# Per-batch split of the activations into high and low float32r halves: source of the high half, and the semaphores and schedule around it

A Trainium2 kernel in raw Bass, reviewed for correctness before it was run.

## The reference

~~~python
import numpy as np
import jax
import jax.numpy as jnp
def _softmax(x, axis=-1):
    return jax.nn.softmax(x, axis=axis)
def _gelu(x):
    return jax.nn.gelu(x, approximate=True)
def _silu(x):
    return jax.nn.silu(x)
def _sigmoid(x):
    return jax.nn.sigmoid(x)
def _layernorm(x, axis=-1, eps=1e-05):
    m = jnp.mean(x, axis=axis, keepdims=True)
    v = jnp.var(x, axis=axis, keepdims=True)
    return (x - m) / jnp.sqrt(v + eps)
def _scatter_add(tgt, idx, src, axis=0):
    return tgt.at[idx].add(src)
def _segment_sum(src, seg, n):
    return jax.ops.segment_sum(src, seg, n)
kernel_name = 'mk_adaln_ffn_d2_seqx_r4_f29fa9'
def setup_inputs(seed: int=0):
    np.random.seed(seed)
    _w = jnp.asarray
    def _rec_inputs():
        import jax
        import jax.numpy as jnp
        _rk = jax.random.key(seed)
        x = -7.109e-05 + 0.9999 * jax.random.normal(jax.random.fold_in(_rk, 1), (8, 256, 1024), jnp.float32)
        _lenS = 256 - jax.random.randint(jax.random.fold_in(_rk, 7), (8,), 0, max(1, 256 // 4) + 1, jnp.int32)
        _lenS2 = 256 - jax.random.randint(jax.random.fold_in(_rk, 8), (8,), 0, max(1, 256 // 4) + 1, jnp.int32)
        condB_thresholds = jax.random.uniform(jax.random.fold_in(_rk, 11), (8,), jnp.float32, 0.0, 1.82799)
        condB_deltas = jax.random.uniform(jax.random.fold_in(_rk, 12), (8,), jnp.float32, 0.0, 0.0232459)
        condB_zeropoints = jax.random.uniform(jax.random.fold_in(_rk, 13), (8,), jnp.float32, 0.0, 243)
        itok_B_0_2 = jax.random.randint(jax.random.fold_in(_rk, 14), (8,), 0, 3, jnp.int32)
        return (x, condB_thresholds, condB_deltas, condB_zeropoints, itok_B_0_2)
    x, condB_thresholds, condB_deltas, condB_zeropoints, itok_B_0_2 = _rec_inputs()
    def _L0_cond_setup():
        import jax, jax.numpy as jnp
        import numpy as np
        N_LEVELS = 64
        key = jax.random.key(seed)
        k1, k2, k3, k4 = jax.random.split(key, 4)
        x = jax.random.normal(k1, (4, 1024, 1024), dtype=jnp.float32)
        G = 4
        thresholds = jnp.sort(jax.random.uniform(k2, (G,), minval=0.2, maxval=3.0))[::-1].astype(jnp.float32)
        deltas = (jax.random.uniform(k3, (G,)) * 0.02 + 0.005).astype(jnp.float32)
        zero_points = jnp.round(jax.random.uniform(k4, (G,)) * (N_LEVELS - 1)).astype(jnp.float32)
        return {'x': x, 'thresholds': thresholds, 'deltas': deltas, 'zero_points': zero_points}
    _L0_cond_all = _L0_cond_setup()
    _L0_cond_in = {k: v for k, v in _L0_cond_all.items() if k in ()}
    del _L0_cond_all
    def _L0_ffn_setup():
        import jax, jax.numpy as jnp
        import numpy as np
        LORA_SCALE = 16.0 / jnp.sqrt(16.0)
        TOP_K = 2
        key = jax.random.key(seed)
        k1, k2, k3, k4 = jax.random.split(key, 4)
        B_, S, D, O, E, R = (4, 512, 1024, 1024, 4, 16)
        x = jax.random.normal(k1, (B_, S, D), dtype=jnp.float32)
        router_w = jax.random.normal(k2, (E, D), dtype=jnp.float32) * 0.02
        A = jax.random.normal(k3, (E, R, D), dtype=jnp.float32) * 0.02
        B = jax.random.normal(k4, (O,), dtype=jnp.float32)
        B = jax.random.normal(k4, (E, O, R), dtype=jnp.float32) * 0.02
        return {'x': x, 'router_w': router_w, 'A': A, 'B': B}
    _L0_ffn_all = _L0_ffn_setup()
    _L0_ffn_in = {k: v for k, v in _L0_ffn_all.items() if k in ('router_w', 'A', 'B')}
    del _L0_ffn_all
    def _L1_cond_setup():
        import jax, jax.numpy as jnp
        import numpy as np
        B, S, D_IN, D_OUT = (4, 512, 1024, 1024)
        R, NUM_LABELERS = (32, 5)
        LORA_SCALING = 16 / 32
        key = jax.random.key(seed)
        k1, k2, k3, k4, k5 = jax.random.split(key, 5)
        x = jax.random.normal(k1, (B, S, D_IN), dtype=jnp.float32)
        labeler_index = jax.random.randint(k2, (B,), 0, NUM_LABELERS, dtype=jnp.int64)
        W = jax.random.normal(k3, (D_OUT, D_IN), dtype=jnp.float32) * 0.02
        lora_A = jax.random.normal(k4, (NUM_LABELERS, D_IN, R), dtype=jnp.float32) * 0.02
        lora_B_w = jax.random.normal(k5, (D_OUT, R), dtype=jnp.float32) * 0.02
        return {'x': x, 'labeler_index': labeler_index, 'W': W, 'lora_A': lora_A, 'lora_B_w': lora_B_w}
    _L1_cond_all = _L1_cond_setup()
    _L1_cond_in = {k: v for k, v in _L1_cond_all.items() if k in ('W', 'lora_A', 'lora_B_w')}
    del _L1_cond_all
    def _L1_ffn_setup():
        import jax, jax.numpy as jnp
        import numpy as np
        B, T, D_IN, D_OUT = (8, 512, 1024, 1024)
        N_LORAS, RANK = (16, 32)
        SCALING = 1.0
        key = jax.random.key(seed)
        ks = jax.random.split(key, 8)
        std = 1.0 / D_IN ** 0.5
        x = jax.random.normal(ks[0], (B, T, D_IN), dtype=jnp.float32)
        idx = jax.random.randint(ks[1], (B,), 0, N_LORAS)
        gate = jax.nn.one_hot(idx, N_LORAS, dtype=jnp.float32)
        kernel = jax.random.normal(ks[2], (D_IN, D_OUT), dtype=jnp.float32) * std
        bias = jnp.zeros((D_OUT,), dtype=jnp.float32)
        lora_A = jax.random.normal(ks[3], (N_LORAS, RANK, D_IN), dtype=jnp.float32) * std
        lora_B = jax.random.normal(ks[4], (N_LORAS, D_OUT, RANK), dtype=jnp.float32) * 0.01
        lora_A_shared = jax.random.normal(ks[5], (RANK, D_IN), dtype=jnp.float32) * std
        lora_B_shared = jax.random.normal(ks[6], (D_OUT, RANK), dtype=jnp.float32) * 0.01
        return {'x': x, 'gate': gate, 'kernel': kernel, 'bias': bias, 'lora_A': lora_A, 'lora_B': lora_B, 'lora_A_shared': lora_A_shared, 'lora_B_shared': lora_B_shared}
    _L1_ffn_all = _L1_ffn_setup()
    _L1_ffn_in = {k: v for k, v in _L1_ffn_all.items() if k in ('gate', 'kernel', 'bias', 'lora_A', 'lora_B', 'lora_A_shared', 'lora_B_shared')}
    del _L1_ffn_all
    return {'x': x, 'condB_thresholds': condB_thresholds, 'condB_deltas': condB_deltas, 'condB_zeropoints': condB_zeropoints, 'itok_B_0_2': itok_B_0_2, 'L0_ffn_router_w': _L0_ffn_in['router_w'], 'L0_ffn_A': _L0_ffn_in['A'], 'L0_ffn_B': _L0_ffn_in['B'], 'L1_cond_W': _L1_cond_in['W'], 'L1_cond_lora_A': _L1_cond_in['lora_A'], 'L1_cond_lora_B_w': _L1_cond_in['lora_B_w'], 'L1_ffn_gate': _L1_ffn_in['gate'], 'L1_ffn_kernel': _L1_ffn_in['kernel'], 'L1_ffn_bias': _L1_ffn_in['bias'], 'L1_ffn_lora_A': _L1_ffn_in['lora_A'], 'L1_ffn_lora_B': _L1_ffn_in['lora_B'], 'L1_ffn_lora_A_shared': _L1_ffn_in['lora_A_shared'], 'L1_ffn_lora_B_shared': _L1_ffn_in['lora_B_shared']}
def reference(x, condB_thresholds, condB_deltas, condB_zeropoints, itok_B_0_2, L0_ffn_router_w, L0_ffn_A, L0_ffn_B, L1_cond_W, L1_cond_lora_A, L1_cond_lora_B_w, L1_ffn_gate, L1_ffn_kernel, L1_ffn_bias, L1_ffn_lora_A, L1_ffn_lora_B, L1_ffn_lora_A_shared, L1_ffn_lora_B_shared):
    import jax
    import jax.numpy as jnp
    def _L0_cond_ref(x, thresholds, deltas, zero_points):
        import jax, jax.numpy as jnp
        import numpy as np
        N_LEVELS = 64
        G = thresholds.shape[0]
        gi = jnp.sum(jnp.abs(x)[..., None] <= thresholds, axis=-1)
        idx = jnp.minimum(gi, G - 1)
        d = deltas[idx]
        zp = zero_points[idx]
        x_quant = jnp.clip(jnp.round(x / d) + zp, 0, N_LEVELS - 1)
        x_dequant = (x_quant - zp) * d
        return jnp.where(gi == G, jnp.float32(0), x_dequant)
    def _L0_ffn_ref(x, router_w, A, B):
        import jax, jax.numpy as jnp
        import numpy as np
        LORA_SCALE = 16.0 / jnp.sqrt(16.0)
        TOP_K = 2
        D = x.shape[-1]
        flat = x.reshape(-1, D)
        logits = flat @ router_w.T
        topk_vals, topk_idx = jax.lax.top_k(logits, TOP_K)
        sparse = jnp.full_like(logits, -jnp.inf)
        rows = jnp.arange(logits.shape[0])[:, None]
        sparse = sparse.at[rows, topk_idx].set(topk_vals)
        gates = jax.nn.softmax(sparse, axis=-1)
        mid = jnp.einsum('tf,erf->ter', flat, A)
        all_deltas = jnp.einsum('ter,eor->teo', mid, B) * LORA_SCALE
        delta = jnp.einsum('te,teo->to', gates, all_deltas)
        return delta.reshape(*x.shape[:-1], -1)
    def _L1_cond_ref(x, labeler_index, W, lora_A, lora_B_w):
        import jax, jax.numpy as jnp
        import numpy as np
        B, S, D_IN, D_OUT = (4, 512, 1024, 1024)
        R, NUM_LABELERS = (32, 5)
        LORA_SCALING = 16 / 32
        base = jnp.einsum('bsi,oi->bso', x, W)
        labelers_A = lora_A[labeler_index]
        low = jnp.einsum('bsi,bir->bsr', x, labelers_A)
        delta = jnp.einsum('bsr,or->bso', low, lora_B_w) * LORA_SCALING
        return base + delta
    def _L1_ffn_ref(x, gate, kernel, bias, lora_A, lora_B, lora_A_shared, lora_B_shared):
        import jax, jax.numpy as jnp
        import numpy as np
        B, T, D_IN, D_OUT = (8, 512, 1024, 1024)
        N_LORAS, RANK = (16, 32)
        SCALING = 1.0
        base_out = jnp.matmul(x, kernel) + bias
        b = gate.shape[0]
        x_flat = x.reshape(b, -1, x.shape[-1])
        A_eff = jnp.einsum('bn,nri->bri', gate, lora_A)
        B_eff = jnp.einsum('bn,nor->bor', gate, lora_B)
        Ax = jnp.einsum('bri,bti->btr', A_eff, x_flat)
        delta_flat = jnp.einsum('bor,btr->bto', B_eff, Ax)
        Ax_s = jnp.einsum('ri,bti->btr', lora_A_shared, x_flat)
        delta_flat = delta_flat + jnp.einsum('or,btr->bto', lora_B_shared, Ax_s)
        delta = delta_flat.reshape(x.shape[:-1] + (kernel.shape[-1],))
        return base_out + (SCALING * delta).astype(base_out.dtype)
    x = x + _L0_ffn_ref(_L0_cond_ref(x, condB_thresholds, condB_deltas, condB_zeropoints), L0_ffn_router_w, L0_ffn_A, L0_ffn_B)
    x = x + _L1_ffn_ref(_L1_cond_ref(x, itok_B_0_2, L1_cond_W, L1_cond_lora_A, L1_cond_lora_B_w), L1_ffn_gate, L1_ffn_kernel, L1_ffn_bias, L1_ffn_lora_A, L1_ffn_lora_B, L1_ffn_lora_A_shared, L1_ffn_lora_B_shared)
    return x
_drawn_inputs = setup_inputs
def setup_inputs(seed=0):
    import zlib
    import numpy as np
    out = dict(_drawn_inputs(seed))
    spreads = {'L1_ffn_bias': (0.0, 0.1)}
    factors = {'L1_cond_lora_A': 2.748,
     'L1_cond_lora_B_w': 2.745,
     'L1_ffn_lora_A': 2.753,
     'L1_ffn_lora_B': 2.755,
     'L1_ffn_lora_A_shared': 2.772,
     'L1_ffn_lora_B_shared': 2.782}
    for name, (base, spread) in spreads.items():
        noise = np.random.default_rng([zlib.crc32(name.encode()), seed]).standard_normal(out[name].shape)
        drawn = base * np.exp(spread * noise) if base else spread * noise
        out[name] = jnp.asarray(drawn.astype(out[name].dtype))
    for name, factor in factors.items():
        out[name] = (out[name] * factor).astype(out[name].dtype)
    return out
~~~

## The kernel before

This version passed the check below.

Parts that the change does not touch are left out, as marked.

~~~python
import numpy as np
import concourse.bass as bass
from concourse import mybir
F32 = mybir.dt.float32
F32R = mybir.dt.float32r
I16 = mybir.dt.int16
I32 = mybir.dt.int32
U8 = mybir.dt.uint8
ALU = mybir.AluOpType
ACT = mybir.ActivationFunctionType
AX = mybir.AxisListType.X
P = 128
BATCH = 8
TOK = 256
TT = TOK // P
D = 1024
KT = D // P
G = 8
E, R0 = 4, 16
ER = E * R0
RT = ER + E
R = 32
NL = 16
RG = P // NL
NG = R // RG
LAB = 5
HALF = D // 2
HALVES = 2
STEPS = HALVES * KT
BG = P // R
LEVELS = 63.0
TOP_K = 2.0
ZSLOTS = 4
KPARTS = 4
WARM, WARMUPS = 256, 7
LORA0 = 4.0
LORA1 = 0.5
def build(nc, a, out_t, itok):
# ... lines 39 to 55 left out
    xq, _ = place("xq", [P, 2, KT, TOK], F32)
    xs, xs_at = place("xs", [P, KT, TOK], F32)
    ost, ost_at = place("ost", [P, TT, D], F32)
    x_hi, x_hi_at = place("x_hi", [P, 2, KT, TOK], F32R)
    x_lo, x_lo_at = place("x_lo", [P, 2, KT, TOK], F32R)
    ub, ub_at = place("ub", [P, 2, KT, 2 * R], F32)
    tb, tb_at = place("tb", [P, 2, D], F32)
# ... lines 63 to 115 left out
    t_dram = nc.dram_tensor("t_dram", (R, BATCH, D), F32).ap()
    u_dram = nc.dram_tensor("u_dram", (BATCH, P, KT, R), F32).ap()
    bank = [nc.alloc_psum_tensor(f"bank{i}", [P, HALF], F32)[:] for i in range(8)]
# ... lines 119 to 122 left out
    tbank = [midbank, zbank]
    ubank = [(obank[3] if i == 1 else sbank[0])[:, 0:BATCH * R] for i in range(KT)]
    kbank = [[kfirst[o % len(kfirst)] for o in range(KT)], [zbank if o == KT - 2 else sbank[1] for o in range(KT)]]
    mgbank = midbank[:, HALF // 2:HALF]
    sem = nc.alloc_semaphore
    bdmask_in, ident_in, before_in, ab_in, bw_in, itok_in, alt_in, ra_in = (
        sem(n) for n in ("bdmask_in", "ident_in", "before_in", "ab_in", "bw_in", "itok_in", "alt_in", "ra_in"))
    lb_in = [sem(f"lb_in{g}") for g in range(NG)]
    xq_in = [sem("xq_in0"), sem("xq_in1")]
    k2_in, w_in, bet_in = sem("k2_in"), [sem("w_in0"), sem("w_in1")], sem("bet_in")
    bias_in, x_done = sem("bias_in"), sem("x_done")
    ones_made, bias_hi_made, bias_made, taken = sem("ones_made"), sem("bias_hi_made"), sem("bias_made"), sem("taken")
    lora_in = [sem(f"lora_in{g}") for g in range(NG)]
    small_in, warm_made = sem("small_in"), sem("warm_made")
    k_part_in = [sem(f"k_part_in{i}") for i in range(KPARTS)]
    ab_hi_made, ab_lo_made = sem("ab_hi_made"), sem("ab_lo_made")
    xs_in, z_read = sem("xs_in"), sem("z_read")
    u_stored = [sem("u_stored0"), sem("u_stored1")]
    ub_in = [sem("ub_in0"), sem("ub_in1")]
    tb_in = [sem("tb_in0"), sem("tb_in1")]
    t_stored = [sem(f"t_stored{g}") for g in range(NG)]
    x_first_in = sem("x_first_in")
    out_stored = [sem("out_stored0"), sem("out_stored1")]
    ident_made = sem("ident_made")
    tables, table_step, gmix_made = sem("tables"), sem("table_step"), sem("gmix_made")
    afull, afree, afree_late, tfull = sem("afull"), sem("afree"), sem("afree_late"), sem("tfull")
    cfull, cbd_made = sem("cfull"), sem("cbd_made")
    kp_read = sem("kp_read")
    vfull, v_lo_made, v_made, v_copied = sem("vfull"), sem("v_lo_made"), sem("v_made"), sem("v_copied")
    bwp_padded, bwp_hi_made, bwp_made = sem("bwp_padded"), sem("bwp_hi_made"), sem("bwp_made")
    t_made = sem("t_made")
    kfull, k_sum, kp_hi_made, kp_lo_made = sem("kfull"), sem("k_sum"), sem("kp_hi_made"), sem("kp_lo_made")
    w_hi_made, w_lo_made = sem("w_hi_made"), sem("w_lo_made")
    ufull, u_made = sem("ufull"), sem("u_made")
    ofull, p_hi_made, ofree = sem("ofull"), sem("p_hi_made"), sem("ofree")
    abs_made, levels_made, raised = sem("abs_made"), sem("levels_made"), sem("raised")
    valued, begun, masked, merged = sem("valued"), sem("begun"), sem("masked"), sem("merged")
    mid_made, gate_step, gap_made, exp_made = sem("mid_made"), sem("gate_step"), sem("gap_made"), sem("exp_made")
    gates_made = sem("gates_made")
    mg_made, mgt_full, mgt_made = sem("mg_made"), sem("mgt_full"), sem("mgt_made")
    x_hi_made, x_lo_made, x_hi_in, x_neg_made, x_lo_in = (
        sem(n) for n in ("x_hi_made", "x_lo_made", "x_hi_in", "x_neg_made", "x_lo_in"))
    bet_hi_made, bet_lo_made, bpfull, bp_made = sem("bet_hi_made"), sem("bet_lo_made"), sem("bpfull"), sem("bp_made")
    bp_lo_made, bp_copied = sem("bp_lo_made"), sem("bp_copied")
    mg_zeroed = sem("mg_zeroed")
    bufull, bu_made = sem("bufull"), sem("bu_made")
    zfull, zt_made = sem("zfull"), sem("zt_made")
    XPARTS = 2
    XK = KT // XPARTS
    RING = len(obank)
    CRING = len(cols)
    TILES = TT * HALVES
    AHEAD = 2
    LAGS = [(2, 4, 5, 6, 7, 9), (2, 3, 3, 4, 4, 5), (3, 4, 4, 5, 6, 8), (3, 6, 6, 7, 8, 10), (2, 5, 5, 6, 8, 9), (2, 3, 3, 3, 4, 5), (1, 2, 2, 4, 4, 5), (2, 2, 3, 3, 4, 6)]
    TAKEN = [0, 1, 0, 2, 2, 2, 1, 1, 1, 1, 1, 1, 1, 1, 1, 1, 1, 2]
    ORDER = [(c, g) for c in range(BATCH) for g in range(G)]
    SLOTS = STEPS + BATCH * KT
    LAST = STEPS + BATCH * KT - 8
    rest, room = len(ORDER) - AHEAD - sum(TAKEN), LAST + 1 - len(TAKEN)
    TAKEN += [(i + 1) * rest // room - i * rest // room for i in range(room)]
    TAKEN += [0] * (SLOTS - len(TAKEN))
    starts = [AHEAD + sum(TAKEN[:i]) for i in range(SLOTS + 1)]
    GROUPS = [ORDER[starts[i]:starts[i + 1]] for i in range(SLOTS)] + [[]]
    DONE = [max([-1] + [i for i in range(SLOTS) if (c, G - 1) in GROUPS[i]]) for c in range(BATCH)]
    MID, RANK, EXP, GATE, TURN, OUT = {}, {}, {}, {}, {}, {}
    for c, d in enumerate(DONE):
        mid_at, rank_at, exp_at, gate_at, turn_at, out_at = LAGS[c]
        MID[d + mid_at], RANK[d + rank_at], EXP[d + exp_at], GATE[d + gate_at], TURN[d + turn_at] = c, c, c, c, c
        OUT[d + out_at if c < ZSLOTS else max(d + out_at, STEPS + (c - ZSLOTS + 1) * KT)] = c
    OUT = {c: at for at, c in OUT.items()}
    OUT_AT = OUT
    OUT = {at: c for c, at in OUT_AT.items()}
    XAT, ZAT = (2, 4), 4
    V_AT = (4, 10)
    AB_PARTS = [(0, slice(0, D)), (1, slice(0, HALF)), (1, slice(HALF, D))]
    LOADS = STEPS - 2
    TLAG = 3
    def step_of(m):
        return m if m < KT else m + 2
    def load_of(n):
        return n if n < KT else 2 * KT - 1 - n if n < KT + 2 else n - 2
    def tile_of(n):
        return n if n < KT else STEPS - 1 - n
    def side(n):
        return n % 2 if n < KT else (n + 1) % 2
    def former(m):
        return {KT: KT - 1, KT + 1: KT - 2}.get(m, m - 2)
    ZEND = [max(b * KT - 1, OUT_AT[b] - STEPS, 1) for b in range(BATCH)]
    CLOSE = [max(b * KT + 1, ZEND[b] + 1) for b in range(BATCH)]
    LAG = 3
    TAKE = [max(2 * q + 1, CLOSE[q // TILES]) + LAG for q in range(BATCH * TILES)]
    def slot(b, j):
        return STEPS + b * KT + j
    HOMES = [[0, 1, 2, 3]]
    for c in range(1, BATCH):
        first, second, third, fourth = HOMES[-1]
        HOMES.append([third, fourth, second, first])
    def acc(c):
        return HOMES[c][0]
    def turn(c, g):
        return HOMES[c][0 if g == 0 else 1 + (g - 1) % 3]
    def group(g):
        return slice(G - 1 - g, G - g)
    x_v, w_v, k_v = a["xt"], a["w"], a["k"]
    KO = KT // KPARTS
    with nc.allow_non_contiguous_dma(reason="rows of 1 KB and small constants"), nc.Block() as block:
        @block.gpsimd
        def _(pool):
            def quant_input(c):
                if c == 1:
                    pool.wait_ge(w_in[0], 16 * 2)
                if c >= 2:
                    pool.wait_ge(levels_made, (c - 1) * G)
                    pool.wait_ge(abs_made, c - 1)
                pool.dma_start(xq[:, c % 2], x_v[c]).then_inc(xq_in[c % 2], 16)
            def x_split(c):
                if c == 1:
                    pool.wait_ge(ofull, STEPS)
                else:
                    pool.wait_ge(x_done, c - 1)
                pool.dma_start(x_hi[:, c % 2], x_v[c]).then_inc(x_hi_in, 16)
                for p in range(XPARTS):
                    part = slice(p * XK, (p + 1) * XK)
                    pool.wait_ge(x_neg_made, (c - 1) * XPARTS + p + 1)
                    pool.dma_start(x_lo[:, c % 2, part], x_v[c][:, part], accum_op=ALU.add).then_inc(x_lo_in, 16)
            for c in range(1, 4):
                quant_input(c)
            for c in range(1, BATCH):
                x_split(c)
                if c + 3 < BATCH:
                    quant_input(c + 3)
        @block.sync
        def _(sp):
            sp.dma_start(small, a["small"]).then_inc(small_in, 16)
            sp.dma_start(itok_sb, itok).then_inc(itok_in, 16)
            for g in range(NG):
                sp.dma_start(la[:, g], a["la"][:, g]).then_inc(lora_in[g], 16)
            sp.dma_start(bw, a["bw"]).then_inc(bw_in, 16)
            sp.dma_start(ab_raw, a["ab"]).then_inc(ab_in, 16)
            sp.dma_start(wst[0], w_v[0]).then_inc(w_in[0], 16)
            for i in range(KPARTS):
                sp.dma_start(kst[:, i * KO:(i + 1) * KO], k_v[0, :, i * KO:(i + 1) * KO]).then_inc(k_part_in[i], 16)
            sp.dma_start(ident_raw, a["ident"]).then_inc(ident_in, 16)
            sp.dma_start(bdmask, a["bdmask"]).then_inc(bdmask_in, 16)
            sp.dma_start(xq[:, 0], x_v[0]).then_inc(x_first_in, 16)
            sp.dma_start(wst[1], w_v[1]).then_inc(w_in[1], 16)
            sp.wait_ge(itok_in, 16)
            label = [sp.value_load(itok_sb[0:1, b:b + 1], min_val=0, max_val=LAB - 1) for b in range(BATCH)]
            for b in range(BATCH):
                sp.dma_start(alt[b % BG * R:(b % BG + 1) * R, b // BG],
                             a["alt"][bass.ds(label[b], 1)].rearrange("o r i -> (o r) i")).then_inc(alt_in, 16)
            for g in range(NG):
                sp.dma_start(lb[:, g], a["lb"][:, g]).then_inc(lb_in[g], 16)
            sp.dma_start(before, a["before"]).then_inc(before_in, 16)
            sp.dma_start(ra, a["ra"]).then_inc(ra_in, 16)
            def table_rows(g):
                sp.wait_ge(t_made, HALVES * (g + 1))
                at = g // 2 * 2 * R
                sp.dma_start(t_dram[g * RG:(g + 1) * RG].rearrange("r b d -> (r b) d"), tst[at:at + 2 * R, g % 2]).then_inc(t_stored[g], 16)
# ... lines 282 to 290 left out
            for m in range(2, LOADS):
                n = step_of(m)
                sp.wait_ge(w_hi_made, former(m) + 1)
                sp.wait_ge(w_lo_made, former(m) + 1)
                sp.wait_ge(ufull, min(former(m) + 1, KT))
                sp.dma_start(wst[side(n)], w_v[tile_of(n)]).then_inc(w_in[side(n)], 16)
                if m == 2:
                    sp.wait_ge(kp_hi_made, KT)
                    sp.wait_ge(kp_lo_made, KT)
                    sp.dma_start(kst, k_v[1]).then_inc(k2_in, 16)
                if m - 2 < KT:
                    u_store(m - 2)
                if 0 <= m - TLAG < NG:
                    table_rows(m - TLAG)
                if m == KT + 2:
                    for g in range(NG):
                        sp.wait_ge(t_stored[g], 16)
                    sp.wait_ge(kfull, HALVES * KT)
                    for s in range(2):
                        rows(s)
                    sp.dma_start(bias_raw, a["bias"]).then_inc(bias_in, 16)
            for s in range(2):
                sp.wait_ge(u_stored[s], 16 * KT // 2)
            sp.wait_ge(w_hi_made, LOADS - 1)
            sp.wait_ge(w_lo_made, LOADS - 1)
            sp.dma_start(bet, a["bet"]).then_inc(bet_in, 16)
            sp.wait_ge(w_hi_made, LOADS)
            sp.wait_ge(w_lo_made, LOADS)
            for b in range(2):
                adapters(b)
            sp.wait_ge(ofull, STEPS)
            sp.dma_start(xs, x_v[0]).then_inc(xs_in, 16)
            def xs_load(b):
                sp.wait_ge(x_lo_made, XPARTS)
                sp.wait_ge(z_read, b)
                sp.dma_start(xs, x_v[b]).then_inc(xs_in, 16)
                if b + 1 < BATCH:
                    adapters(b + 1)
            xs_load(1)
            for b in range(BATCH):
                if b + 2 < BATCH:
                    xs_load(b + 2)
                for t in range(TT):
                    if b + 1 < BATCH:
                        sp.wait_ge(taken, b * TILES + (t + 1) * HALVES)
                        sp.dma_start(out_t[b, t], ost[:, t]).then_inc(out_stored[t], 16)
                    else:
                        for h in range(HALVES):
                            at = slice(h * HALF, (h + 1) * HALF)
                            sp.wait_ge(taken, b * TILES + t * HALVES + h + 1)
                            sp.dma_start(out_t[b, t, :, at], ost[:, t, at]).then_inc(out_stored[t], 16)
                if b + 2 < BATCH:
                    sp.wait_ge(ofull, STEPS + (b + 1) * TILES)
                    rows(b + 2)
            for t in range(TT):
                sp.wait_ge(out_stored[t], 16 * (BATCH - 1 + HALVES))
        @block.scalar
        def _(act):
            def magnitude(c):
                if c:
                    act.wait_ge(masked, c * (G - 1))
                nc.scalar.activation(absx, xq[:, c % 2], ACT.Abs).then_inc(abs_made, 1)
            def levels(c, g):
                if g == 0 and c == 0:
                    act.wait_ge(x_first_in, 16)
                elif g == 0:
                    act.wait_ge(xq_in[c % 2], 16 * ((c + 1) // 2))
                if c * G + g >= 2:
                    act.wait_ge(raised, c * G + g - 1)
                nc.scalar.activation(level[:, g % 2], xq[:, c % 2], ACT.Copy, scale=inv[:, group(g)]).then_inc(levels_made, 1)
            def raise_levels(c, g):
                act.wait_ge(levels_made, c * G + g + 1)
# ... lines 363 to 380 left out
            def weight_hi(m):
                n = step_of(m)
                act.wait_ge(w_in[side(n)], 16 * (m // 2 + 1))
                if n >= 2:
                    act.wait_ge(ofull, n - 1)
                nc.scalar.activation(w_hi[side(n)], wst[side(n)], ACT.Copy).then_inc(w_hi_made, 1)
            def kp_split(h):
                for o in range(KT):
                    act.wait_ge(k_sum, h * KT + o + 1)
                    if h == 1 and o < KT - 1:
                        act.wait_ge(kp_read, o + 1)
                    elif h == 1:
                        act.wait_ge(ofull, KT)
                    if h == 1:
                        act.wait_ge(vfull, 1)
                    nc.scalar.activation(kp_hi[:, o], kst[:, o], ACT.Copy).then_inc(kp_hi_made, 1)
            def v_lo_rows(h):
                act.wait_ge(vfull, h + 1)
                for g in range(2):
                    act.wait_ge(t_stored[g], 16)
                nc.scalar.activation(tb[R:2 * R, 0, h * HALF:(h + 1) * HALF], vbank[h][0:R], ACT.Copy, scale=LORA1).then_inc(v_lo_made, 1)
            def v_copy():
                act.wait_ge(v_made, HALVES)
                nc.scalar.activation(tb[R:2 * R, 1], tb[R:2 * R, 0], ACT.Copy).then_inc(v_copied, 1)
            def bwp_hi():
                act.wait_ge(bw_in, 16)
                nc.scalar.activation(bwp_k[:, :, R:2 * R], bw[:, :, 0:R], ACT.Copy).then_inc(bwp_hi_made, 1)
            def gate_exp(c):
                act.wait_ge(gap_made, c + 1)
                nc.scalar.activation(expo, gap, ACT.Exp).then_inc(exp_made, 1)
            def gated_out(c):
                act.wait_ge(mgt_full, c + 1)
                if c >= ZSLOTS:
                    act.wait_ge(ofull, STEPS + (c - ZSLOTS + 1) * TILES)
                nc.scalar.activation(zt[2 * R:P, c % ZSLOTS], mgbank[ER:2 * ER, 0:TOK], ACT.Copy).then_inc(mgt_made, 1)
            def x_part(p):
                act.wait_ge(xs_in, 16)
                act.wait_ge(ofull, STEPS)
                part = slice(p * XK, (p + 1) * XK)
                nc.scalar.activation(x_hi[:, 0, part], xs[:, part], ACT.Copy).then_inc(x_hi_made, 1)
            def x_neg(c, p):
                act.wait_ge(x_hi_in, 16 * c)
                part = slice(p * XK, (p + 1) * XK)
                nc.scalar.activation(x_lo[:, c % 2, part], x_hi[:, c % 2, part].bitcast(F32), ACT.Copy, scale=-1.0).then_inc(x_neg_made, 1)
            def bu_out(c):
                act.wait_ge(bufull, c + 1)
                if c >= 2:
                    act.wait_ge(zfull, c - 1)
                nc.scalar.activation(bu[2 * R:P, c % 2], zbank[ER:2 * ER, TOK:TOK + 2 * R], ACT.Copy).then_inc(bu_made, 1)
            def bp_lo_out():
                for h in range(HALVES):
                    act.wait_ge(bpfull, h + 1)
                    for g in range(2, NG):
                        act.wait_ge(t_stored[g], 16)
                    nc.scalar.activation(tb[2 * R:P, 0, h * HALF:(h + 1) * HALF], sbank[h][0:ER], ACT.Copy).then_inc(bp_lo_made, 1)
            def bp_copy():
                act.wait_ge(bp_made, HALVES)
                nc.scalar.activation(tb[2 * R:P, 1], tb[2 * R:P, 0], ACT.Copy).then_inc(bp_copied, 1)
            def bias_hi():
                act.wait_ge(bias_in, 16)
                nc.scalar.activation(bias, bias_raw, ACT.Copy).then_inc(bias_hi_made, 1)
            def out_tile(n):
                c, (t, h) = n // TILES, divmod(n % TILES, HALVES)
                act.wait_ge(ofull, STEPS + n + 1)
                if c:
                    act.wait_ge(out_stored[t], 16 * c)
                nc.scalar.activation(ost[:, t, h * HALF:(h + 1) * HALF], cols[n % CRING], ACT.Copy).then_inc(taken, 1)
            def rows_out(n):
                g, h = divmod(n, HALVES)
                act.wait_ge(tfull, n + 1)
                at = g // 2 * 2 * R
                nc.scalar.activation(tst[at:at + 2 * R, g % 2, h * HALF:(h + 1) * HALF], tbank[g % 2][h * 2 * R:(h + 1) * 2 * R],
                                     ACT.Copy).then_inc(t_made, 1)
            for m in range(KT // 4):
                act.wait_ge(afull, m + 1)
                for i in range(2):
                    last = nc.scalar.activation(
                        aefft[:, 2 * m + i].rearrange("p (b g r) -> p b g r", b=BATCH, g=NG),
                        obank[m][:, i * BATCH * R:(i + 1) * BATCH * R].rearrange("p (g r b) -> p b g r", g=NG, b=BATCH), ACT.Copy)
                last.then_inc(afree, 1)
            act.wait_ge(ab_in, 16)
            for part in AB_PARTS:
                nc.scalar.activation(ab[(slice(None),) + part], ab_raw[(slice(None),) + part], ACT.Copy).then_inc(ab_hi_made, 1)
            weight_hi(0)
            kp_split(0)
            bwp_hi()
            act.wait_ge(ident_in, 16)
            nc.scalar.activation(ident, ident_raw, ACT.Copy).then_inc(ident_made, 1)
            def u_out(n):
                act.wait_ge(ufull, n + 1)
                if n >= 2:
                    act.wait_ge(u_stored[n % 2], 16 * (n // 2))
                nc.scalar.activation(ust[:, n % 2], ubank[n], ACT.Copy).then_inc(u_made, 1)
            act.wait_ge(tables, 1)
            def p_out(n):
                act.wait_ge(ofull, n + 1)
                h, i = n // KT, tile_of(n)
                nc.scalar.activation(p_hi[:, h, i], obank[n % RING], ACT.Copy).then_inc(p_hi_made, 1)
            levels(0, 0)
            raise_levels(0, 0)
# ... lines 481 to 491 left out
            levels(0, 2)
            for n in range(STEPS):
                if n > 1 and n + 1 < STEPS and n + 1 not in (KT, KT + 1):
                    weight_hi(load_of(n + 1))
                if n == KT:
# ... lines 497 to 506 left out
                if n - 3 == V_AT[1]:
                    v_copy()
                if n == STEPS - 1:
                    act.wait_ge(ofull, STEPS - 1)
                    act.wait_ge(bet_in, 16)
                    nc.scalar.activation(betp, bet, ACT.Copy).then_inc(bet_hi_made, 1)
                if n in OUT:
                    gated_out(OUT[n])
                if n == STEPS - 2:
                    bias_hi()
                if n == 0:
# ... lines 518 to 523 left out
                if n in EXP:
                    gate_exp(EXP[n])
            p_out(STEPS - 1)
            for p in range(XPARTS):
                x_part(p)
            for c, g in GROUPS[STEPS + 1]:
                quant(c, g)
            bp_lo_out()
            bu_out(0)
            for q in range(BATCH * KT + LAG + 1):
                b, j = divmod(q, KT)
                if q - 1 in ZEND:
                    z = ZEND.index(q - 1)
                    act.wait_ge(zfull, z + 1)
                    if z >= ZSLOTS:
                        act.wait_ge(ofull, STEPS + (z - ZSLOTS + 1) * TILES)
                    nc.scalar.activation(zt[0:2 * R, z % ZSLOTS], zbank[0:2 * R, 0:TOK], ACT.Copy).then_inc(zt_made, 1)
                if q == 2:
                    bp_copy()
# ... lines 543 to 550 left out
                if slot(b, j) in EXP:
                    gate_exp(EXP[slot(b, j)])
                if b + 1 < BATCH and j in XAT:
                    x_neg(b + 1, XAT.index(j))
                if b + 1 < BATCH and j == ZAT:
                    bu_out(b + 1)
            for n in range(BATCH * TILES):
# ... lines 558 to 560 left out
        def _(dve):
            def value(c, g):
                dve.wait_ge(raised, c * G + g + 1)
                v = val[:, turn(c, g)]
                nc.vector.tensor_scalar(v, v, width[:, group(g)], unshift[:, group(g)], ALU.min, ALU.add).then_inc(valued, 1)
            def mask(c, g):
                if g == 1:
# ... lines 568 to 572 left out
            def merge(c, g):
                dve.wait_ge(valued, c * G + g + 1)
                dve.wait_ge(masked, c * (G - 1) + g)
                if g == 1:
                    dve.wait_ge(begun, c + 1)
                else:
                    dve.wait_ge(merged, c * (G - 1) + g - 1)
                nc.vector.copy_predicated(val[:, acc(c)], inside[:, g % 2], val[:, turn(c, g)]).then_inc(merged, 1)
# ... lines 581 to 593 left out
            def weight_lo(m):
                n = step_of(m)
                dve.wait_ge(w_hi_made, m + 1)
                if n >= 2:
                    dve.wait_ge(ofull, n - 1)
                nc.vector.tensor_tensor(w_lo[side(n)], wst[side(n)], w_hi[side(n)].bitcast(F32), ALU.subtract).then_inc(w_lo_made, 1)
            def v_add(h):
                dve.wait_ge(v_lo_made, h + 1)
                row = tb[R:2 * R, 0, h * HALF:(h + 1) * HALF]
                nc.vector.scalar_tensor_tensor(row, vbank[h][R:2 * R], LORA1, row, ALU.mult, ALU.add).then_inc(v_made, 1)
            def bp_add(h):
                dve.wait_ge(bp_lo_made, h + 1)
                at = slice(h * HALF, (h + 1) * HALF)
                nc.vector.tensor_tensor(tb[2 * R:P, 0, at], sbank[h][ER:2 * ER], tb[2 * R:P, 0, at], ALU.add).then_inc(bp_made, 1)
            def k_add(h, o):
                if h:
                    dve.wait_ge(k2_in, 16)
                else:
                    dve.wait_ge(k_part_in[o // KO], 16)
                dve.wait_ge(kfull, h * KT + o + 1)
                nc.vector.tensor_tensor(kst[:, o], kbank[h][o], kst[:, o], ALU.add).then_inc(k_sum, 1)
            def kp_lo_part(h):
                if h:
# ... lines 617 to 633 left out
            GATE_STEPS = 10
# ... lines 635 to 637 left out
            def order(c):
# ... lines 639 to 654 left out
                dve.wait_ge(gate_step, n + 5)
                nc.vector.tensor_tensor(beats, beats, ties, ALU.add).then_inc(gate_step, 1)
                dve.wait_ge(gate_step, n + 6)
                nc.vector.reduce_sum(rank, beats, AX).then_inc(gate_step, 1)
# ... lines 659 to 671 left out
            def x_part(p):
                dve.wait_ge(x_hi_made, p + 1)
                part = slice(p * XK, (p + 1) * XK)
                nc.vector.tensor_tensor(x_lo[:, 0, part], xs[:, part], x_hi[:, 0, part].bitcast(F32),
                                        ALU.subtract).then_inc(x_lo_made, 1)
            for m in range(KT // 4, KT // 2):
                dve.wait_ge(afull, m + 1)
# ... lines 679 to 683 left out
            def ab_lo(n):
                dve.wait_ge(ab_hi_made, n + 1)
                at = (slice(2 * R, 3 * R) if n else slice(R, 2 * R),) + AB_PARTS[n]
                nc.vector.tensor_tensor(ab[at], ab_raw[at], ab[at].bitcast(F32), ALU.subtract).then_inc(ab_lo_made, 1)
            ab_lo(0)
# ... lines 689 to 711 left out
            def p_out(n):
# ... lines 713 to 716 left out
                nc.vector.tensor_tensor(p_lo[:, h, i], obank[n % RING], p_hi[:, h, i].bitcast(F32), ALU.subtract).then_inc(ofree, 1)
            for n in range(STEPS):
                if 1 < n < KT:
                    k_add(1, n - 2)
                if n == KT:
                    k_add(1, KT - 1)
                    kp_lo_part(1)
                if n and n + 1 < STEPS and n + 1 not in (KT, KT + 1):
                    weight_lo(load_of(n + 1))
                if n:
                    p_out(n - 1)
                if n - 1 in V_AT:
                    v_add(V_AT.index(n - 1))
                if n == STEPS - 1:
                    dve.wait_ge(bet_hi_made, 1)
                    nc.vector.tensor_tensor(betp[:, :, 0:ER], bet[:, :, 0:ER], betp[:, :, ER:2 * ER].bitcast(F32), ALU.subtract).then_inc(bet_lo_made, 1)
# ... lines 733 to 736 left out
                ranks(n)
            p_out(STEPS - 1)
            for p in range(XPARTS):
                x_part(p)
            dve.wait_ge(bias_hi_made, 1)
# ... lines 742 to 752 left out
        def _(pe):
# ... lines 754 to 792 left out
            for o in range(KT):
                if o < KT // 2:
                    pe.wait_ge(afree, o // 2 + 1)
                else:
                    pe.wait_ge(afree_late, o // 2 - KT // 4 + 1)
                last = mm(cbank[:, 0:BATCH * R], bw[:, o], aefft[:, o], start=o == 0, stop=o == KT - 1)
# ... lines 799 to 816 left out
            def table_product(n):
# ... lines 818 to 821 left out
                elif g == 1:
                    pe.wait_ge(k_sum, KT)
                else:
                    pe.wait_ge(t_made, HALVES * (g - 1))
                mm(tbank[g % 2][h * 2 * R:(h + 1) * 2 * R], gm, lb[:, g, h * HALF:(h + 1) * HALF], start=True, stop=True).then_inc(tfull, 1)
            def mid(c):
                pe.wait_ge(merged, (c + 1) * (G - 1))
                pe.wait_ge(ra_in, 16)
                if c:
                    pe.wait_ge(mgt_made, c)
                else:
                    pe.wait_ge(v_made, 1)
                for t in range(TT):
# ... lines 835 to 845 left out
            def z_begin(c):
# ... lines 847 to 849 left out
                if c:
                    pe.wait_ge(zt_made, c)
                    pe.wait_ge(bu_made, c)
                else:
                    pe.wait_ge(v_made, HALVES)
                for k in range(KT):
                    last = mm(zbank[ER:2 * ER, TOK:TOK + 2 * R], bet[:, k, ER:2 * ER], ub[:, t, k], start=k == 0, stop=k == KT - 1)
                last.then_inc(bufull, 1)
                pe.wait_ge(xs_in, 16 * (c + 1))
                for k in range(KT):
                    last = mm(zbank[0:2 * R, 0:TOK], ub[:, t, k], xs[:, k], start=k == 0, stop=False)
                last.then_inc(z_read, 1)
            def z_end(c):
                pe.wait_ge(bu_made, c + 1)
                pe.wait_ge(mgt_made, c + 1)
                mm(zbank[0:2 * R, 0:TOK], bu[2 * R:P, c % 2], zt[2 * R:P, c % ZSLOTS], start=False, stop=True).then_inc(zfull, 1)
            for n in range(STEPS):
                h, i = n // KT, tile_of(n)
                if n < KT - 1:
                    u_product(n)
                    if n:
                        u_adapters(n)
                    else:
                        for k in range(len(kfirst), KT):
                            k_update(0, k)
# ... lines 875 to 881 left out
                for o in range(KT):
# ... lines 883 to 892 left out
                    if n == KT - 1 and o == KT - 2:
                        k_update(1, n)
                last.then_inc(ofull, 1)
                if n == 0:
                    u_adapters(0)
                if n < NG:
                    for i in range(HALVES):
                        table_product(n * HALVES + i)
                if n == KT - 1:
                    u_product(n)
                    u_adapters(n)
                if 0 < n < KT - 1:
                    k_update(1, n - 1)
                if n in V_AT:
                    v_product(V_AT.index(n))
                if n in MID and h:
                    mid(MID[n])
                if n in TURN:
                    gated_turn(TURN[n])
            pe.wait_ge(bet_lo_made, 1)
            pe.wait_ge(k_sum, HALVES * KT)
            for h in range(HALVES):
                for o in range(KT):
                    k = tile_of(h * KT + o)
                    pe.wait_ge(ofree, h * KT + o + 1)
                    mm(sbank[h], betp[:, k], p_hi[:, h, k], start=o == 0, stop=False)
                    last = mm(sbank[h], betp[:, k], p_lo[:, h, k], start=False, stop=o == KT - 1)
                last.then_inc(bpfull, 1)
            z_begin(0)
            def close(n):
                c, (t, h) = n // TILES, divmod(n % TILES, HALVES)
                mm(cols[n % CRING], zt[:, c % ZSLOTS, t * P:(t + 1) * P], tb[:, c % 2, h * HALF:(h + 1) * HALF],
                   start=False, stop=True).then_inc(ofull, 1)
            for q in range(BATCH * KT):
                b, j = divmod(q, KT)
                n, part = divmod(q, 2)
                s, (t, h) = b % 2, divmod(n % TILES, HALVES)
                if q == 0:
                    pe.wait_ge(x_lo_made, XPARTS)
                elif j == 0:
                    pe.wait_ge(x_hi_in, 16 * b)
                    pe.wait_ge(x_lo_in, 16 * b * XPARTS)
                if part == 0:
                    if n < RING:
                        pe.wait_ge(ofree, STEPS)
                    elif n < CRING:
                        pe.wait_ge(bp_made, HALVES)
                    else:
                        pe.wait_ge(taken, n - CRING + 1)
                o, at = cols[n % CRING], slice(t * P, (t + 1) * P)
                if part == 0:
                    if n == 0:
                        pe.wait_ge(ones_made, 1)
                        pe.wait_ge(bias_made, 1)
                    mm(o, ones, bias[:, h * HALF:(h + 1) * HALF], start=True, stop=False)
                for k in range(part * KT // 2, (part + 1) * KT // 2):
                    mm(o, x_hi[:, s, k, at], p_hi[:, h, k], start=False, stop=False)
                    mm(o, x_hi[:, s, k, at], p_lo[:, h, k], start=False, stop=False)
                    last = mm(o, x_lo[:, s, k, at], p_hi[:, h, k], start=False, stop=False)
                if j == KT - 1:
                    last.then_inc(x_done, 1)
                if q in ZEND:
                    z_end(ZEND.index(q))
                if q in CLOSE:
                    c = CLOSE.index(q)
                    pe.wait_ge(zt_made, c + 1)
                    pe.wait_ge(tb_in[c % 2], 16 * (c // 2 + 1))
                    pe.wait_ge(v_made, HALVES)
                    pe.wait_ge(v_copied, 1)
                    pe.wait_ge(bp_made, HALVES)
                    if c:
                        pe.wait_ge(bp_copied, 1)
                    for m in range(c * TILES, min((c + 1) * TILES, (q + 1) // 2)):
                        close(m)
                elif part and q > CLOSE[b]:
                    close(n)
                if slot(b, j) in MID:
                    mid(MID[slot(b, j)])
                if slot(b, j) in TURN:
                    gated_turn(TURN[slot(b, j)])
                if b + 1 < BATCH and j == ZAT:
                    z_begin(b + 1)
def kernel(**inputs):
# ... lines 976 to 981 left out
    arrays = {
        "xt": c(v["x"].reshape(BATCH, TOK, KT, P).transpose(0, 3, 2, 1)),
        "small": c(np.concatenate([
            np.broadcast_to(np.concatenate([v["condB_thresholds"], v["condB_deltas"], v["condB_zeropoints"]]), (P, 3 * G)),
            np.tile(v["L1_ffn_gate"].T, (RG, 1)), (i16[:, None] // NL == np.arange(RG)[None, :]).astype(np.float32)], axis=1)),
        "ra": c(np.concatenate([v["L0_ffn_A"].reshape(ER, D), v["L0_ffn_router_w"]]).reshape(RT, KT, P).transpose(2, 1, 0)),
        "bet": c(np.tile(v["L0_ffn_B"].reshape(E, KT, P, R0).transpose(2, 1, 0, 3).reshape(P, KT, ER), (1, 1, 2))),
        "w": c(v["L1_cond_W"].reshape(KT, P, KT, P).transpose(2, 1, 0, 3)),
        "k": c(v["L1_ffn_kernel"].reshape(KT, P, HALVES, HALF).transpose(2, 1, 0, 3)),
        "ab": c(np.tile(np.stack([v["L1_ffn_lora_A_shared"], v["L1_ffn_lora_B_shared"].T], 1), (3, 1, 1))),
        "la": c(v["L1_ffn_lora_A"].transpose(1, 0, 2).reshape(NG, P, D).transpose(1, 0, 2)),
        "lb": c(v["L1_ffn_lora_B"].transpose(2, 0, 1).reshape(NG, P, D).transpose(1, 0, 2)),
        "bw": c(np.tile(v["L1_cond_lora_B_w"].reshape(KT, P, R).transpose(1, 0, 2), (1, 1, BG))),
# ... lines 995 to 1003 left out
    aps = {k: nc.dram_tensor(f"{k}_in", x.shape, mybir.dt.from_np(x.dtype), kind="ExternalInput").ap() for k, x in arrays.items()}
    out_t = nc.dram_tensor("out_t", (BATCH, TT, P, D), F32, kind="ExternalOutput").ap()
# ... lines 1006 to 1010 left out
~~~

## The change

For batches 1 to 7 the high half `x_hi` was fetched from DRAM by a second casting DMA on the gpsimd queue. The new version makes it with a ScalarE copy from `xs`, which the sync queue already loads for the adapter product, so one 1 MiB load per batch disappears. The low half is still built as `-x_hi` plus an accumulating DMA of `x`. The split moves one step earlier (`XAT = (1, 3)`), and `x_lo_in` becomes one semaphore per buffer side.

~~~diff
--- before.py
+++ after.py
@@ -159,10 +159,11 @@
     valued, begun, masked, merged = sem("valued"), sem("begun"), sem("masked"), sem("merged")
     mid_made, gate_step, gap_made, exp_made = sem("mid_made"), sem("gate_step"), sem("gap_made"), sem("exp_made")
     gates_made = sem("gates_made")
     mg_made, mgt_full, mgt_made = sem("mg_made"), sem("mgt_full"), sem("mgt_made")
-    x_hi_made, x_lo_made, x_hi_in, x_neg_made, x_lo_in = (
-        sem(n) for n in ("x_hi_made", "x_lo_made", "x_hi_in", "x_neg_made", "x_lo_in"))
+    x_hi_made, x_lo_made, x_neg_made = (
+        sem(n) for n in ("x_hi_made", "x_lo_made", "x_neg_made"))
+    x_lo_in = [sem("x_lo_in0"), sem("x_lo_in1")]
     bet_hi_made, bet_lo_made, bpfull, bp_made = sem("bet_hi_made"), sem("bet_lo_made"), sem("bpfull"), sem("bp_made")
     bp_lo_made, bp_copied = sem("bp_lo_made"), sem("bp_copied")
     mg_zeroed = sem("mg_zeroed")
     bufull, bu_made = sem("bufull"), sem("bu_made")
@@ -191,9 +192,9 @@
         OUT[d + out_at if c < ZSLOTS else max(d + out_at, STEPS + (c - ZSLOTS + 1) * KT)] = c
     OUT = {c: at for at, c in OUT.items()}
     OUT_AT = OUT
     OUT = {at: c for c, at in OUT_AT.items()}
-    XAT, ZAT = (2, 4), 4
+    XAT, ZAT = (1, 3), 4
     V_AT = (4, 10)
     AB_PARTS = [(0, slice(0, D)), (1, slice(0, HALF)), (1, slice(HALF, D))]
     LOADS = STEPS - 2
     TLAG = 3
@@ -235,17 +236,12 @@
                     pool.wait_ge(levels_made, (c - 1) * G)
                     pool.wait_ge(abs_made, c - 1)
                 pool.dma_start(xq[:, c % 2], x_v[c]).then_inc(xq_in[c % 2], 16)
             def x_split(c):
-                if c == 1:
-                    pool.wait_ge(ofull, STEPS)
-                else:
-                    pool.wait_ge(x_done, c - 1)
-                pool.dma_start(x_hi[:, c % 2], x_v[c]).then_inc(x_hi_in, 16)
                 for p in range(XPARTS):
                     part = slice(p * XK, (p + 1) * XK)
                     pool.wait_ge(x_neg_made, (c - 1) * XPARTS + p + 1)
-                    pool.dma_start(x_lo[:, c % 2, part], x_v[c][:, part], accum_op=ALU.add).then_inc(x_lo_in, 16)
+                    pool.dma_start(x_lo[:, c % 2, part], x_v[c][:, part], accum_op=ALU.add).then_inc(x_lo_in[c % 2], 16)
             for c in range(1, 4):
                 quant_input(c)
             for c in range(1, BATCH):
                 x_split(c)
@@ -321,8 +317,9 @@
             sp.wait_ge(ofull, STEPS)
             sp.dma_start(xs, x_v[0]).then_inc(xs_in, 16)
             def xs_load(b):
                 sp.wait_ge(x_lo_made, XPARTS)
+                sp.wait_ge(x_hi_made, b * XPARTS)
                 sp.wait_ge(z_read, b)
                 sp.dma_start(xs, x_v[b]).then_inc(xs_in, 16)
                 if b + 1 < BATCH:
                     adapters(b + 1)
@@ -418,10 +415,16 @@
                 act.wait_ge(ofull, STEPS)
                 part = slice(p * XK, (p + 1) * XK)
                 nc.scalar.activation(x_hi[:, 0, part], xs[:, part], ACT.Copy).then_inc(x_hi_made, 1)
             def x_neg(c, p):
-                act.wait_ge(x_hi_in, 16 * c)
+                act.wait_ge(xs_in, 16 * (c + 1))
+                if c == 1:
+                    act.wait_ge(ofull, STEPS)
+                else:
+                    act.wait_ge(x_done, c - 1)
                 part = slice(p * XK, (p + 1) * XK)
+                nc.scalar.activation(x_hi[:, c % 2, part], xs[:, part], ACT.Copy).then_inc(x_hi_made, 1)
+                act.wait_ge(x_hi_made, c * XPARTS + p + 1)
                 nc.scalar.activation(x_lo[:, c % 2, part], x_hi[:, c % 2, part].bitcast(F32), ACT.Copy, scale=-1.0).then_inc(x_neg_made, 1)
             def bu_out(c):
                 act.wait_ge(bufull, c + 1)
                 if c >= 2:
@@ -929,10 +932,9 @@
                 s, (t, h) = b % 2, divmod(n % TILES, HALVES)
                 if q == 0:
                     pe.wait_ge(x_lo_made, XPARTS)
                 elif j == 0:
-                    pe.wait_ge(x_hi_in, 16 * b)
-                    pe.wait_ge(x_lo_in, 16 * b * XPARTS)
+                    pe.wait_ge(x_lo_in[b % 2], 16 * XPARTS * ((b + 1) // 2))
                 if part == 0:
                     if n < RING:
                         pe.wait_ge(ofree, STEPS)
                     elif n < CRING:
~~~

## The check

The check is the build for the chip, then a run in the instruction-level simulator with its race detector on. The run must end, and the outputs must be finite and agree with the reference within bounds. The ways it can end:

A. it passes
B. a data race: two accesses to the same memory (SBUF, PSUM or DRAM) that nothing orders, a PSUM bank conflict among them
C. a semaphore race: a wait that different increments can meet, or an increment or clear that is not ordered with a wait and can change what the wait sees
D. deadlock or hang: instructions wait on each other for ever, whether the build finds the cycle, the simulator stops, or the run times out
E. NaN or inf turns up in an output or on the way
F. wrong values: finite, but they differ from the reference by more than the check allows
G. a read of memory that was never written or still holds another tile's data, or an access out of bounds
H. the build refuses the kernel: no space, an operand or instruction that the hardware rules do not allow, or a check of the builder such as low-precision accumulation
I. the chip stops the program with an error

## The review, before the run

**`xs` lifetime (highest risk: it gains a reader).** `xs` is one buffer. Its readers for batch c are the ScalarE copy in `x_neg(c, p)`, PE's `z_begin(c)`, and for c = 0 ScalarE's and DVE's `x_part`.
- `xs_load(b)` waits `x_hi_made >= b * XPARTS`, `z_read >= b` and `x_lo_made >= 2`.
- `x_part` gives 2 increments of `x_hi_made` and each later batch gives 2, so after batch b-1 the count is exactly 2b. Every reader is covered.
- `xs_in` waits of 16(c+1) are unambiguous. The next load cannot start before both `x_neg` parts and `z_begin` of this batch have passed their waits.

**`x_hi[c%2]`.** The last PE reader is batch c-2, and `x_done >= c-1` covers it. For c = 1, `ofull >= STEPS` is the same guard the old pool DMA had, so any early-phase tenant of that memory is no worse ordered. ScalarE waits `x_hi_made >= c*XPARTS+p+1` before the negated copy (3 for the first, 16 for the last), and the counts match.

**PE's view of `x_hi` without `x_hi_in`.** The chain is `x_hi` copy, `x_hi_made`, negated copy, `x_neg_made`, pool wait, accumulate DMA, `x_lo_in`. PE waits for both parts' DMAs, so both halves of `x_hi` are ordered.

**`x_lo_in[b % 2]`.** Each batch adds 32. The waits for b = 1..7 are 32, 32, 64, 64, 96, 96, 128 on alternating sides, and they match. Batch c+2's DMA follows `x_done >= c+1`, which follows PE's wait for batch c. No later increment can fill an earlier wait.

**`x_lo` rewrite.** The ScalarE write for c follows `x_done >= c-1`. PE had already waited for the earlier DMA into that side. For c = 2 the DVE-written half is ordered through `x_lo_made` at q = 0.

**Deadlock.** ScalarE now blocks at q = 8b+1 on `xs_load(b+1)` and `x_done >= b`.
- Using G = 8, `DONE` is 5, 12, 20, 31, 41, 52, 62, 72. `ZEND` is 1, 7, 15, 25, 34, 41, 51, 62. `CLOSE` is 2, 9, 17, 26, 35, 42, 52, 63.
- For b >= 2, `xs_load(b+1)` stands behind the stores of batch b-2, whose last tile is taken at ScalarE q = 8b-6. It also needs `z_begin(b)`, at PE q = 8b-4, whose `zt_made >= b` comes at ScalarE q = `ZEND[b-1]`+1 <= 8b-4. All precede 8b+1.
- Tight case b = 6: ScalarE q = 49 needs `taken` 20 (q = 42), `z_begin(6)` (PE q = 44, `zt_made` at q = 42) and `x_done` 6 (PE q = 47). All are reachable.
- For b = 0, `z_begin(0)` needs only ScalarE work before the loop.
- Stores of batch c-1 now sit behind `x_neg(c, 1)` at q = 8c-5. `out_tile` first needs them at 8c+4 or later.
- Pool: `x_split(c)` follows `quant_input(c+2)`. For c = 5 that needs 48 levels, made no later than q = 36, while PE needs the data at q = 40. `x_neg` itself no longer waits for pool, so that dependence shrinks.

**Same-slot order.** At q = 1 the first `x_neg` no longer follows the `zfull` wait of q = 2, which also implied `bias_made`. This would matter only if `bias_raw` lay under the first half of `x_lo[:, 1]`. Its load during the step loop waits for `kfull`, which suggests it reuses a table or adapter buffer. The layout lines are hidden, so this place deserves the least trust.

**Numerics and build.** The ScalarE copy from fp32 to F32R is the instruction batch 0 already uses. The low half still subtracts the actual rounded `x_hi`, so a rounding difference from the DMA cast cancels. Shapes `[P, XK, TOK]` agree. The semaphore total is unchanged. PSUM use is untouched.

**Uninitialised reads.** `x_lo` is written by ScalarE before the accumulate reads it, through `x_neg_made`. This is safe.

Chances: A 0.88, B 0.05, C 0.02, D 0.02, E 0.003, F 0.01, G 0.007, H 0.008, I 0.002.
Forecast: A

## The result

The version passed the check. It also gave the right result on a Trainium2 chip.

## An earlier try

An earlier version of this change failed with a semaphore race:

~~~text
SemaphoreRace: Pool (I-132) increments semaphore 199:x_lo_in from 32 to 48 and is not ordered after PE (I-3157)'s wait for it >= 32, which can be met by Pool (I-125) (incremented it to 16), Pool (I-127) (incremented it to 32) and also by Pool (I-127) (incremented it to 32) and this update: on hardware the wait may pass after either.
~~~

From that version to this one:

~~~diff
--- before.py
+++ after.py
@@ -154,20 +154,21 @@
     kfull, k_sum, kp_hi_made, kp_lo_made = sem("kfull"), sem("k_sum"), sem("kp_hi_made"), sem("kp_lo_made")
     w_hi_made, w_lo_made = sem("w_hi_made"), sem("w_lo_made")
     ufull, u_made = sem("ufull"), sem("u_made")
     ofull, p_hi_made, ofree = sem("ofull"), sem("p_hi_made"), sem("ofree")
     abs_made, levels_made, raised = sem("abs_made"), sem("levels_made"), sem("raised")
     valued, begun, masked, merged = sem("valued"), sem("begun"), sem("masked"), sem("merged")
     mid_made, gate_step, gap_made, exp_made = sem("mid_made"), sem("gate_step"), sem("gap_made"), sem("exp_made")
     gates_made = sem("gates_made")
     mg_made, mgt_full, mgt_made = sem("mg_made"), sem("mgt_full"), sem("mgt_made")
-    x_hi_made, x_lo_made, x_neg_made, x_lo_in = (
-        sem(n) for n in ("x_hi_made", "x_lo_made", "x_neg_made", "x_lo_in"))
+    x_hi_made, x_lo_made, x_neg_made = (
+        sem(n) for n in ("x_hi_made", "x_lo_made", "x_neg_made"))
+    x_lo_in = [sem("x_lo_in0"), sem("x_lo_in1")]
     bet_hi_made, bet_lo_made, bpfull, bp_made = sem("bet_hi_made"), sem("bet_lo_made"), sem("bpfull"), sem("bp_made")
     bp_lo_made, bp_copied = sem("bp_lo_made"), sem("bp_copied")
     mg_zeroed = sem("mg_zeroed")
     bufull, bu_made = sem("bufull"), sem("bu_made")
     zfull, zt_made = sem("zfull"), sem("zt_made")
     XPARTS = 2
     XK = KT // XPARTS
     RING = len(obank)
     CRING = len(cols)
@@ -233,19 +234,19 @@
                     pool.wait_ge(w_in[0], 16 * 2)
                 if c >= 2:
                     pool.wait_ge(levels_made, (c - 1) * G)
                     pool.wait_ge(abs_made, c - 1)
                 pool.dma_start(xq[:, c % 2], x_v[c]).then_inc(xq_in[c % 2], 16)
             def x_split(c):
                 for p in range(XPARTS):
                     part = slice(p * XK, (p + 1) * XK)
                     pool.wait_ge(x_neg_made, (c - 1) * XPARTS + p + 1)
-                    pool.dma_start(x_lo[:, c % 2, part], x_v[c][:, part], accum_op=ALU.add).then_inc(x_lo_in, 16)
+                    pool.dma_start(x_lo[:, c % 2, part], x_v[c][:, part], accum_op=ALU.add).then_inc(x_lo_in[c % 2], 16)
             for c in range(1, 4):
                 quant_input(c)
             for c in range(1, BATCH):
                 x_split(c)
                 if c + 3 < BATCH:
                     quant_input(c + 3)
         @block.sync
         def _(sp):
             sp.dma_start(small, a["small"]).then_inc(small_in, 16)
@@ -926,19 +927,19 @@
                 mm(cols[n % CRING], zt[:, c % ZSLOTS, t * P:(t + 1) * P], tb[:, c % 2, h * HALF:(h + 1) * HALF],
                    start=False, stop=True).then_inc(ofull, 1)
             for q in range(BATCH * KT):
                 b, j = divmod(q, KT)
                 n, part = divmod(q, 2)
                 s, (t, h) = b % 2, divmod(n % TILES, HALVES)
                 if q == 0:
                     pe.wait_ge(x_lo_made, XPARTS)
                 elif j == 0:
-                    pe.wait_ge(x_lo_in, 16 * b * XPARTS)
+                    pe.wait_ge(x_lo_in[b % 2], 16 * XPARTS * ((b + 1) // 2))
                 if part == 0:
                     if n < RING:
                         pe.wait_ge(ofree, STEPS)
                     elif n < CRING:
                         pe.wait_ge(bp_made, HALVES)
                     else:
                         pe.wait_ge(taken, n - CRING + 1)
                 o, at = cols[n % CRING], slice(t * P, (t + 1) * P)
                 if part == 0:
~~~

## Why

The change removes a DMA, with the orders it gave, and adds a reader of `xs`. It holds because each link lost has a replacement on a line.

**`x_lo_in`.** The earlier try decides this place. It kept one counter, with PE waiting for `16 * b * XPARTS`.
- The wait for 32 is batch 1's, in trip q = 8. The two increments to 16 and 32 are batch 1's two parts, and the one from 32 to 48 is batch 2's first part.
- Batch 2's accumulate follows `x_neg(2, 0)`, which needs `x_done >= 1`. PE posts that in trip q = 7, one trip before its wait. Among its other waits, `xs_in` for batch 2 needs `z_read >= 2`, which PE posts in trip q = 4.
- So three DMAs could be feeding a wait meant for two. The tool says the wait can be met "also by Pool (I-127) (incremented it to 32) and this update". PE could then read an `x_lo` part that has not landed.

With one counter per side, the next increment on the same side belongs to batch b + 2. Its `x_neg` waits `x_done >= b + 1`, posted by batch b's last matmuls, after PE's wait for batch b. The threshold `16 * XPARTS * ((b + 1) // 2)` gives 32, 32, 64, 64, 96, 96, 128, and each side has received exactly that.

Keeping the old threshold on the split semaphores would hang (not run). At q = 16 PE would ask 64 of side 0, which has 32. The rest comes from batch 4, which waits for `x_done >= 3`, and PE posts that only at q = 23.

**`xs`.** ScalarE now reads it for every batch. `sp.wait_ge(x_hi_made, b * XPARTS)` holds the reload until both copies of batch b − 1 are done, and `z_read` covers PE. Without the new line, the visible waits of `xs_load(2)` would be `x_lo_made`, met by batch 0, and `z_read >= 2`. PE's read behind the latter follows `zt_made` from ScalarE's trip q = 2, but nothing visible puts it after the copy in `x_neg(1, 1)` at q = 3. By the printed lines that would be a data race (not run).

**`x_hi`.** The old pool waits on `ofull` and `x_done` moved into `x_neg`, ahead of the copy. From c = 2 on, `x_done` keeps ScalarE off a side that PE still reads for batch c − 2. PE no longer waits for `x_hi` directly. It waits for `x_lo_in`, which follows `x_neg_made`, which follows the negated copy, which follows `act.wait_ge(x_hi_made, c * XPARTS + p + 1)`.

**Numbers.** `xs` and the accumulate both take `x_v[c]`, and the low half subtracts the `x_hi` actually stored.

**Not settled.** The version before passed with a single `x_lo_in`. There `x_neg` waited for a later DMA on the same gpsimd queue, the `x_hi` load. The Trainium skill's page "DMA: Bandwidth & Descriptors" says that a semaphore increment lands after every earlier write of its SDMA engine, and that SWDGE posts from all 16. That makes the removed load the likely lost link, but the detector's own rule is not shown. The earlier try also already had `XAT = (1, 3)`, so the runs do not separate the two causes. The gain in time is not shown either.

## On a chip

The version gave the right result on a Trainium2 chip, but a right result there shows one timing and not every timing. The Trainium skill's page "DMA: Bandwidth & Descriptors" says that two DMAs in flight on one semaphore can fill a count before the first has fully landed. By the code, each wait on a side of `x_lo_in` needs all increments issued on that side so far, so this case is closed by order and not by luck.

## The review in hindsight

The forecast of A was right. The step that decided it is "Batch c+2's DMA follows `x_done >= c+1`, which follows PE's wait for batch c. No later increment can fill an earlier wait." That is the property the earlier try lacked. The review tested it as an order between a wait and a later increment, beyond matching the counts 32, 32, 64 and so on.

The `xs` paragraph was also right to list the readers and to match each with a wait of the reload; ScalarE's batch 0 `x_part` enters there through its increments of `x_hi_made`. The deadlock trace named the tight trips with numbers, and the run ended.

The place it trusted least, `bias_raw` possibly lying under `x_lo[:, 1]`, rests on layout lines that are left out above. The check found nothing there.

## What to carry to other kernels

When a DMA or a wait is removed, list the orders it gave besides its own data: a semaphore that was safe with it may lose its order, as the earlier try's `x_lo_in` probably did here. For every wait on a counter fed by several DMAs, find the next increment and show that it can be issued only after that wait has passed, or only after all the DMAs that the wait counts have landed. A counter per buffer side, with its threshold counted afresh per side, can give this where reuse of the side already waits for the consumer; check that order, and that each wait asks for all increments of its side so far. When a buffer gains a reader, check that its reload is ordered after that reader as well.
